# A change to a kernel

A Trainium2 kernel in raw Bass. Each change is traced through the code before it is run; then its result is given, and at the end why.

## The inputs

The reference program's inputs, by name, type and shape:

~~~text
L0_attn_x: float32 [4, 2048, 256]
L0_attn_W_in: float32 [256, 264]
L0_attn_b_in: float32 [264]
L0_attn_W_g: float32 [264, 8]
L0_attn_b_g: float32 [8]
L0_attn_W_out: float32 [264, 256]
L0_attn_b_out: float32 [256]
L0_ffn_wg: float32 [32, 256]
L0_ffn_w1: float32 [32, 256, 256]
L0_ffn_w2: float32 [32, 256, 256]
L0_ffn_w3: float32 [32, 256, 256]
L0_ffn_sw1: float32 [256, 256]
L0_ffn_sw2: float32 [256, 256]
L0_ffn_sw3: float32 [256, 256]
~~~

## The kernel

This version passes the check below. Parts that the changes do not touch are left out, as marked.

~~~python
import concourse.bass as bass
from concourse import mybir
from contextlib import ExitStack
F32 = mybir.dt.float32
F32R = mybir.dt.float32r
BF16 = mybir.dt.bfloat16
I32 = mybir.dt.int32
U32 = mybir.dt.uint32
ALU = mybir.AluOpType
ACT = mybir.ActivationFunctionType
X = mybir.AxisListType.X
P = 128
D = 256
KD = D // P
B, S = 4, 2048
N = B * S
TILES = N // P
GT = 4
GN = GT * P
GROUPS = N // GN
SD = 8
E = 32
# ... lines 23 to 25 left out
CAP = int(1.25 * N * K / E)
PAIR = 2 * P
PAIRS = CAP // PAIR - 1
STRIDE = CAP + PAIR
LOGIT_ROW = 64
GATE_COLS = LOGIT_ROW + E
NORM_CHUNKS = ((0,), (1,), (2, 3), (4, 5, 6, 7), (8, 9, 10, 11), (12, 13, 14, 15))
ROW = D + 1 + E
# ... lines 34 to 38 left out
SLOTS = 4
POOL_ADDS = range(13, CHUNKS - 1, 2)
A_PAIRS = N // PAIR
EPS_LN = 1e-5
EPS_W = 1e-9
# ... lines 44 to 49 stand in the diff
    ctx = ExitStack()
    with ctx:
        def sb(name, shape, dt=F32):
            return ctx.enter_context(nc.sbuf_tensor(name, shape, dt))
# ... lines 54 to 63 left out
        w_hl = [sb(f"w_hl{n}", [P, 6, KD, D], F32R) for n in range(2)]
        raw = sb("raw", [P, 3, KD * D])
        rows = [sb(f"rows{n}", [P, GT, ROW]) for n in range(SLOTS)]
# ... lines 67 to 71 left out
        yw = sb("yw", [P, 2, D])
        ident = sb("ident", [P, P])
        before = sb("before", [P, P], BF16)
        ones = sb("ones", [P, P], BF16)
# ... lines 76 to 85 left out
        rstd = sb("rstd", [P, SLOTS * GT])
        shift = sb("shift", [P, SLOTS * GT])
        logits = sb("logits", [P, GT, E])
        ex = sb("ex", [P, GT, E])
# ... lines 90 to 99 left out
        sel_sum = sb("sel_sum", [P, GT])
        dest_top = sb("dest_top", [P, GT, 8])
        dest_idx = [sb(f"dest_idx{n}", [P, GT, K], U32) for n in range(SLOTS)]
        seen_new = sb("seen_new", [P, E])
# ... lines 104 to 110 stand in the diff
            wch = sb_first("wch", [P, KD, D])
            wcl = sb_first("wcl", [P, KD, D])
            wgh = sb_first("wgh", [P, KD, GATE_COLS])
            wgl = sb_first("wgl", [P, KD, GATE_COLS])
# ... lines 115 to 138 stand in the diff
        def carve(parts, n):
            at[0] += n
            return scratch[0:parts, at[0] - n:at[0]]
        s_win = carve(P, KD * (D + SD)).rearrange("p (k c) -> p k c", k=KD)
# ... lines 143 to 154 left out
        s_norm = [carve(P, SLOTS * GT) for _ in range(3)]
        xt, pb = bank("xt"), bank("pb")
        h1, h3, yb, gb = bank("h1"), bank("h3"), bank("yb"), bank("gb")
        ls = [bank("ls0"), bank("ls1")]
        banks = [xt, pb, h1, h3, yb, gb] + ls
# ... lines 160 to 166 stand in the diff
        setup_loaded = sem("setup_loaded")
        small_loaded = sem("small_loaded")
        bias_moved = sem("bias_moved")
# ... lines 170 to 194 left out
        h3_ready = sem("h3_ready")
# ... lines 196 to 199 left out
        down_ready = sem("down_ready")
# ... lines 201 to 215 left out
        scattered = [sem(f"scattered{n}") for n in range(SLOTS)]
        cnt_ready = sem("cnt_ready")
        count_step = sem("count_step")
        counts_ready = sem("counts_ready")
        zero_ready = sem("zero_ready")
# ... lines 221 to 224 left out
        row_loaded = [sem(f"row_loaded{n}") for n in range(len(row_in))]
        meta_taken = sem("meta_taken")
        y_ready = sem("y_ready")
        added = [sem(f"added{n}") for n in range(PAIRS + 1)]
# ... lines 229 to 253 left out
        def y_buf(c):
# ... lines 255 to 258 left out
        def norm_chunk(g):
            return next(n for n, groups in enumerate(NORM_CHUNKS) if g in groups)
        def norm_cols(chunk):
            groups = NORM_CHUNKS[chunk]
            return slice(groups[0] % SLOTS * GT, (groups[-1] % SLOTS + 1) * GT)
        def norm_column(g):
            return g % SLOTS * GT
        def tile_cols(a, t):
            return a[:, :].rearrange("p (k t c) -> p k t c", k=KD, t=2)[:, :, t, :]
# ... lines 268 to 282 stand in the diff
            def __init__(self, eng, name):
                self.eng, self.pairs, self.fifths = eng, eng.alloc_register(name + "_pair"), \
                    eng.alloc_register(name + "_fifth")
                eng.reg_mov(self.pairs, 0)
                eng.reg_mov(self.fifths, 0)
                self.flags, self.flag = eng.alloc_register(name + "_flags"), eng.alloc_register(name + "_flag")
            def load_flags(self):
                low = self.eng.value_load(flags[0:1, 0:1], min_val=0, max_val=2 ** (E // 2) - 1)
                high = self.eng.value_load(flags[0:1, E // 2:E // 2 + 1], min_val=0, max_val=2 ** (E // 2) - 1)
                self.eng.reg_mov(self.flags, high)
                self.eng.reg_mul(self.flags, self.flags, 2 ** (E // 2))
                self.eng.reg_add(self.flags, self.flags, low)
            def next_flag(self):
                self.eng.reg_alu(self.flag, self.flags, 1, ALU.bitwise_and)
                self.eng.reg_alu(self.flags, self.flags, 1, ALU.logical_shift_right)
                return self.eng.snap(self.flag)
            def now(self):
                return self.eng.snap(self.pairs)
            def fifths_now(self):
                return self.eng.snap(self.fifths)
            def next(self, slot):
                self.eng.reg_add(self.pairs, self.pairs, 1)
                if slot == PAIRS:
                    self.eng.reg_add(self.fifths, self.fifths, 1)
# ... lines 307 to 312 left out
        def _(sp):
            def load_x(g):
                if g >= SLOTS:
                    sp.wait_ge(x_loaded[g % SLOTS], 16 * (g // SLOTS))
                sp.dma_start(x_all[:, GT * g:GT * g + GT, :],
                             x_flat[GN * g:GN * g + GN, :].rearrange("(t p) c -> p t c", p=P)
                             ).then_inc(x_loaded[g % SLOTS], 16)
# ... lines 320 to 322 left out
            sp.dma_start(s_wr, wg).then_inc(wr_loaded, 16)
# ... lines 324 to 329 left out
            with sp.Fori(0, A_PAIRS) as q:
                sp.wait_ge(z_ready, 2 * q + 2)
                sp.dma_start(y_dram[bass.ds(q * PAIR, PAIR), :].rearrange("(t p) c -> p t c", p=P),
                             yw[:, :, :]).then_inc(z_stored, 16)
            def load_raw(e, n):
                sp.wait_ge(wh_ready, 3 * e + 1 + n)
                sp.wait_ge(wl_ready, 3 * e + 1 + n)
                sp.dma_start(raw_view(n), (w1, w3, w2)[n][bass.ds(e, 1), :, :].rearrange("a (k p) n -> p (a k) n", p=P)
                             ).then_inc(raw_loaded[n], 16)
            zeros = sp.alloc_register("sp_zeros")
            sp.reg_mov(zeros, 0)
            def store_zeros(e):
                n = sp.value_load(n_rows[0:1, bass.ds(e, 1)], min_val=0, max_val=CAP)
                stores = sp.value_load(n_zeros[0:1, bass.ds(e, 1)], min_val=1, max_val=PAIRS)
                with sp.Fori(0, stores) as j:
                    row = nc.s_assert_within(e * STRIDE + n + j * PAIR, 0, E * STRIDE - PAIR,
                                             skip_runtime_bounds_check_because="the last store starts before the "
                                             "fifth pair, or there is one store, behind at most CAP rows")
                    sp.dma_start(slot_rows[bass.ds(row, PAIR), :].rearrange("(t p) c -> p t c", p=P),
                                 zero_rows).then_inc(zeros_stored, 16)
                    sp.reg_add(zeros, zeros, 16)
            sp.wait_ge(state_low, A_PAIRS)
            sp.wait_ge(state_high2, A_PAIRS)
# ... lines 353 to 371 stand in the diff
                    sp.wait_ge(xt_ready, this_transposed)
# ... lines 373 to 380 stand in the diff
                    else:
                        load_rows(0, 0, buf)
                with sp.If(fifth > 0):
                    load_rows(e, PAIRS, PAIRS - 1)
                    next_first(PAIRS)
                with sp.If(fifth < 1):
                    next_first(PAIRS - 1)
                if ahead:
                    for n in range(3):
                        if ahead > 1:
                            load_raw(e + 2, n)
# ... lines 392 to 404 stand in the diff
            for _ in range(PAIRS):
                sp.reg_add(taken, taken, 1)
                sp.reg_add(transposed, transposed, 1)
# ... lines 408 to 419 left out
        def _(pool):
            pool.memset(ident[:, :], 0.0).then_inc(consts_ready, 1)
            pool.memset(before[:, :], 0.0).then_inc(consts_ready, 1)
            pool.memset(ones[:, :], 1.0).then_inc(consts_ready, 1)
# ... lines 424 to 437 left out
            for n in range(SLOTS):
                pool.dma_start(primer[0:1, :], wg[n:n + 1, 0:1]).then_inc(scattered[n], 16)
                pool.wait_ge(scattered[n], 16)
            for g in range(GROUPS):
                slot = g % SLOTS
                hold(dispatch_ready, g + 1)
                for t in range(GT):
                    if t == 1:
                        hold(actl_ready, 2 * (2 * g + 2))
                    elif t == 2 and g < GROUPS - 1:
                        hold(h3_ready, 2 * g + 3)
                    elif t == 3 and g < GROUPS - 1:
                        hold(actl_ready, 2 * (2 * g + 3))
                    for k in range(K):
                        pool.indirect_dma_start(
                            slot_rows, bass.IndirectOffsetOnAxis(dest_idx[slot][:, t, k:k + 1], 0),
                            rows[slot][:, t, :], None, bounds_check=slot_bound, oob_is_err=False
                        ).then_inc(scattered[slot], 16)
# ... lines 456 to 484 stand in the diff
            pool.sem_inc(held, 1)
            hold(xh_ready, count.now() + (A_PAIRS + 1))
            hold(xl_ready, count.now() + (A_PAIRS + 1))
            for c in range(CHUNKS):
                pool.dma_start(y_buf(c), y_dram[tail_tokens(c), :].rearrange("(t p) c -> p t c", p=P)
                               ).then_inc(y_loaded[c], 16)
            for c in POOL_ADDS:
                pool.wait_ge(gated, c + 1)
                nc.gpsimd.tensor_tensor(s_all[:, tail_tiles(c), :], s_all[:, tail_tiles(c), :],
                                        x_all[:, tail_tiles(c), :], ALU.add).then_inc(out_ready_pool, 1)
        @block.tensor
        def _(pe):
            mm = nc.tensor.matmul
# ... lines 498 to 527 left out
            mm(ls[0][0:1, 0:D], s_one, s_bout, start=False, stop=True).then_inc(setup_pe, 1)
# ... lines 529 to 534 left out
            def up(p, wts, cols, between=None):
                pe.wait_ge(xh_ready, p + 1)
                pe.wait_ge(xl_ready, p + 1)
                for n, (dst, taken, made) in enumerate(((h1, silu_ready, h1_ready), (h3, act_ready, h3_ready))):
                    if not is_zero(p):
                        pe.wait_ge(taken, p)
                    for m in range(KD):
                        for k in range(KD):
                            out = dst[:, m * PAIR:m * PAIR + PAIR]
                            high = wts[:, 2 * n, k, m * P:m * P + P]
                            low = wts[:, 2 * n + 1, k, m * P:m * P + P]
                            mm(out, high, xh[:, k, cols], start=(k == 0), stop=False)
                            mm(out, low, xh[:, k, cols], start=False, stop=False)
                            ins = mm(out, high, xl[:, k, cols], start=False, stop=(k == KD - 1))
                    ins.then_inc(made, 1)
                    if n == 0 and between is not None:
                        between()
            def down(p, wts, taken):
# ... lines 553 to 555 left out
                for t in range(2):
                    pe.wait_ge(acth_ready, 2 * p + t + 1)
                    pe.wait_ge(actl_ready, 2 * p + t + 1)
                    for k in range(KD):
                        c = k * PAIR + t * P
                        dst = yb[:, t * D:t * D + D]
# ... lines 562 to 564 left out
                ins.then_inc(down_ready, 1)
# ... lines 566 to 577 left out
            def s_inputs(p):
                i = p % 2
                for t in range(2):
                    dst = ls[t]
# ... lines 582 to 588 left out
            def add_states(p, i):
                pe.wait_ge(state_high2, p + 1)
                pe.wait_ge(state_low, p + 1)
                for t in range(2):
                    cols = slice(i * PAIR + t * P, i * PAIR + t * P + P)
                    mm(ls[t][:, 0:D], state_hl[:, cols], wo[:, :], start=False, stop=True).then_inc(ls_ready, 1)
# ... lines 595 to 601 left out
            def gate_inputs(p):
# ... lines 603 to 609 left out
                dst = gb[0:GATE_COLS, 0:PAIR]
# ... lines 611 to 628 left out
            for p in range(A_PAIRS):
                g, i = divmod(p, 2)
                has_next = p < A_PAIRS - 1
# ... lines 632 to 636 left out
                def meanwhile():
                    if has_next:
                        gate_inputs(p + 1)
                    if p > 0:
                        down(p - 1, w_hl[1], [(z_ready, 2 * p - 2)])
# ... lines 642 to 644 left out
                        positions(g)
                up(p, w_hl[1], region(i), meanwhile)
                if has_next:
# ... lines 648 to 654 stand in the diff
                pe.wait_ge(xh_ready, q + A_PAIRS)
                pe.wait_ge(xl_ready, q + A_PAIRS)
                transposes(row_in[buf])
            def down_before(q, wts):
# ... lines 659 to 680 stand in the diff
        def _(sc):
            av = nc.scalar.activation
            n_setup = [0]
# ... lines 684 to 697 left out
            def normalise(g, tiles):
                slot = g % SLOTS
                sc.wait_ge(norm_ready, norm_chunk(g) + 1)
                if g >= SLOTS:
                    sc.wait_ge(scattered[slot], g // SLOTS * SCATTERS + 16)
# ... lines 703 to 724 left out
            def split_high(wts, loads, matrices=range(3)):
                for n in matrices:
                    sc.wait_ge(raw_loaded[n], loads)
                    av(wts[:, 2 * n, :, :], raw_view(n), ACT.Copy).then_inc(wh_ready, 1)
            assert n_setup[0] == SETUP_ACT
            def exps(g):
                sc.wait_ge(centred, g + 1)
                av(ex[:, :, :], ex[:, :, :], ACT.Exp).then_inc(exp_ready, 1)
# ... lines 733 to 736 left out
            def take_logits_t(p):
# ... lines 738 to 740 left out
                av(logits_t[:, :], gb[LOGIT_ROW:GATE_COLS, 0:PAIR], ACT.Copy).then_inc(lt_ready, 1)
# ... lines 742 to 748 left out
            def xhigh(p, cols, wait=None):
                sc.wait_ge(xt_ready, p + 1)
                if wait is not None:
                    sc.wait_ge(*wait)
                av(xh[:, :, cols], xt[:, :].rearrange("p (k t) -> p k t", k=KD), ACT.Copy).then_inc(xh_ready, 1)
            def silu(p):
                sc.wait_ge(h1_ready, p + 1)
                if not is_zero(p):
                    sc.wait_ge(actl_ready, 2 * p)
                av(act[:, :], h1[:, :], ACT.Silu).then_inc(silu_ready, 1)
            def act_high(p):
                sc.wait_ge(act_ready, p + 1)
                if not is_zero(p):
                    sc.wait_ge(down_ready, p)
                for t in range(2):
                    av(tile_cols(acth, t), tile_cols(act, t), ACT.Copy).then_inc(acth_ready, 1)
            def take_z(p):
                sc.wait_ge(down_ready, p + 1)
                if not is_zero(p):
                    sc.wait_ge(z_stored, 16 * p)
                for t in range(2):
                    av(yw[:, t, :], yb[:, t * D:t * D + D], ACT.Copy).then_inc(z_ready, 1)
            def gates(p):
# ... lines 772 to 776 left out
                av(gate, gb[0:SD, 0:PAIR], ACT.Tanh, bias=gate_bias[:, :], scale=0.5).then_inc(tanh_ready, 1)
# ... lines 778 to 796 left out
            for p in range(A_PAIRS):
# ... lines 798 to 813 left out
                if g < GROUPS - 1:
# ... lines 815 to 817 left out
                act_high(p)
            take_z(A_PAIRS - 1)
            split_high(w_hl[0], 32)
# ... lines 821 to 841 stand in the diff
                if c >= len(banks):
                    sc.wait_ge(gated, c + 1 - len(banks))
                av(bank_tiles(c), y_buf(c), ACT.Silu).then_inc(silu_y, 1)
        @block.vector
        def _(ve):
# ... lines 847 to 853 left out
            for values, n in ((g_max, EG), (g_top, 8), (masked, E), (e_top, 8)):
                const(v.memset(values[:, :, n:n + 4], MARKER))
            const(v.memset(wgh[:, :, :].bitcast(F32), 0.0))
            const(v.memset(wgl[:, :, :].bitcast(F32), 0.0))
            const(v.memset(state_hl[0:96, :].bitcast(F32), 0.0))
            const(v.memset(state_hl[96:P, :].bitcast(F32), 1.0))
# ... lines 860 to 865 stand in the diff
                v.memset(pad[:, n:n + 1], 0.0)
            def statistics(g):
                ve.wait_ge(x_loaded[g % SLOTS], g // SLOTS * 16 + 16)
# ... lines 869 to 875 left out
            def variances(chunk):
                cols = norm_cols(chunk)
                ve.wait_ge(mean_ready, (NORM_CHUNKS[chunk][-1] + 1) * GT)
                v.tensor_scalar(sd[:, cols], mean_var[:, cols, 1], EPS_LN, None, ALU.add).then_inc(var_ready, 1)
# ... lines 880 to 882 left out
            def norm_prepare(chunk):
# ... lines 884 to 889 left out
                v.tensor_tensor(newton[:, cols], newton[:, cols], half_var[:, cols], ALU.mult).then_inc(norm_step, 1)
# ... lines 891 to 927 left out
            def split_low(wts, splits, matrices=range(3)):
                for n in matrices:
                    ve.wait_ge(wh_ready, splits + n)
                    v.tensor_tensor(wts[:, 2 * n + 1, :, :], raw_view(n), wts[:, 2 * n, :, :].bitcast(F32),
                                    ALU.subtract).then_inc(wl_ready, 1)
            def xlow(p, cols, wait=None):
                ve.wait_ge(xh_ready, p + 1)
                if wait is not None:
                    ve.wait_ge(*wait)
                v.tensor_tensor(xl[:, :, cols], xt[:, :].rearrange("p (k t) -> p k t", k=KD),
                                xh[:, :, cols].bitcast(F32), ALU.subtract).then_inc(xl_ready, 1)
            def gate_act(p):
                ve.wait_ge(h3_ready, p + 1)
                ve.wait_ge(silu_ready, p + 1)
                v.tensor_tensor(act[:, :], act[:, :], h3[:, :], ALU.mult).then_inc(act_ready, 1)
            def act_low(p):
                if not is_zero(p):
                    ve.wait_ge(down_ready, p)
                for t in range(2):
                    ve.wait_ge(acth_ready, 2 * p + t + 1)
                    v.tensor_tensor(tile_cols(actl, t), tile_cols(act, t), tile_cols(acth, t).bitcast(F32),
                                    ALU.subtract).then_inc(actl_ready, 1)
            def recurrence(p, i, starts):
# ... lines 951 to 959 left out
                before = GN - 1 if i == 0 else PAIR - 1
                v.tensor_tensor_scan(states[:, region(i)], gate, omg, 0.0 if starts else states[:, before:before + 1],
                                     ALU.mult, ALU.add).then_inc(states_ready, 1)
# ... lines 963 to 994 left out
            def mark_best(g, marked, values, best):
                settled(route_step, g * ROUTE_STEPS + step[0])
                for t in range(GT):
                    v.match_replace(marked[:, t, :], best[:, t, :].rearrange("p (a b) -> p a b", b=4)[:, 0::2, :],
                                    values[:, t, :], MARK).then_inc(route_step, 1)
# ... lines 1000 to 1014 left out
            def route_weights(g, slot):
# ... lines 1016 to 1020 left out
                v.tensor_tensor(rows[slot][:, :, WCOL:ROW], sel[:, :, :],
                                over(sel_sum[:, :].unsqueeze(2), [P, GT, E]), ALU.mult).then_inc(route_step, 1)
                step[0] += 1
            def route_place(g):
# ... lines 1025 to 1027 left out
                v.scalar_tensor_tensor(dest[:, :, :], dest[:, :, :], FAR, pos, ALU.mult, ALU.add).then_inc(pos_taken, 1)
                with nc.allow_low_precision(reason="small whole numbers"):
                    route_unlinked(g, v.reduce_sum(seen_new[:, :], chosen[:, :, :].rearrange("p t e -> p e t"), X))
                ve.wait_ge(pos_taken, g + 1)
                route_unlinked(g, v.scalar_tensor_tensor(dest[:, :, :], dest[:, :, :], 1.0, chosen[:, :, :],
                                                         ALU.add, ALU.mult))
            def route_send(g, slot):
                settled(route_step, g * ROUTE_STEPS + step[0])
                for t in range(GT):
                    v.max(dest_top[:, t, :], dest[:, t, :]).then_inc(route_step, 1)
                step[0] += GT
# ... lines 1039 to 1044 stand in the diff
            split_low(w_hl[1], 1)
            norm_prepare(1)
            norm_finish(1)
            recurrence(0, 0, True)
# ... lines 1049 to 1052 left out
            for p in range(A_PAIRS):
                g, i = divmod(p, 2)
                slot = g % SLOTS
                has_next = p < A_PAIRS - 1
                if i == 0 and g in (3, 7, 11):
                    norm_finish(norm_chunk(g + 1))
                if has_next:
                    xlow(p + 1, region(1 - i), (h3_ready, p) if p > 0 else None)
# ... lines 1061 to 1072 left out
                else:
                    route_chosen(g)
                    route_weights(g, slot)
                    if has_next:
                        recurrence(p + 1, 1 - i, g % SLOTS == SLOTS - 1)
                    route_place(g)
                    route_send(g, slot)
                    gate_act(p)
                    if has_next:
                        states_low(p + 1, 1 - i)
                    act_low(p)
                    if g in (0, 1):
                        statistics(5 + 2 * g)
                    elif g in (3, 4, 7, 8):
                        statistics(g + 5)
                    elif g in (5, 9):
                        statistics(g + 6)
                    if g in (1, 5, 9):
                        variances(norm_chunk(g + 3))
                    if g in (0, 2, 6, 10):
# ... lines 1093 to 1099 stand in the diff
            ve.wait_ge(cnt_ready, 1)
            steps = [0]
            def count_link(ins):
                steps[0] += 1
                ins.then_inc(count_step, 1)
                ve.wait_ge(count_step, steps[0])
            count_link(v.tensor_scalar(counts, cnt, float(CAP), None, ALU.min))
            count_link(v.tensor_scalar(n_zeros_f, counts, float(PAIR), 1.0, ALU.is_lt, ALU.add))
            for m in range(2, PAIRS):
# ... lines 1109 to 1115 stand in the diff
            while width < E // 2:
                cols = E - 2 * width + 1
                count_link(v.scalar_tensor_tensor(flags_f[:, 0:cols], flags_f[:, width:width + cols], float(2 ** width),
                                                  flags_f[:, 0:cols], ALU.mult, ALU.add))
                width *= 2
            v.tensor_copy(flags[:, :], flags_f).then_inc(counts_ready, 1)
            split_low(w_hl[0], 4)
            count = PairCounter(ve, "dve")
            def take_meta(q, buf, fills):
                ve.wait_ge(row_loaded[buf], fills * 16)
                v.tensor_copy(meta[:, bass.ds(q % 4, 1), :, :].rearrange("p a t c -> p (a t) c"),
                              row_in[buf][:, :, TOK:ROW]).then_inc(meta_taken, 1)
            def take_y_before(q, e, buf, uses):
                ve.wait_ge(meta_taken, q)
                ve.wait_ge(down_ready, q + A_PAIRS)
                if not is_zero(uses):
                    ve.wait_ge(added[buf], uses)
                for t in range(2):
                    m = meta[:, bass.ds((q + 3) % 4, 1), t, :].rearrange("p a c -> p (a c)")
                    v.tensor_copy(y_idx[:, buf, t:t + 1], m[:, 0:1])
                    v.tensor_scalar(y_out[buf][:, t, :], yb[:, t * D:t * D + D], m[:, bass.ds(e + 1, 1)], None,
                                    ALU.mult).then_inc(y_ready, 1)
            ve.wait_ge(z_stored, 16 * A_PAIRS)
# ... lines 1139 to 1164 stand in the diff
                ve.wait_ge(silu_y, c + 1)
                res = s_all[:, tail_tiles(c), :]
                v.tensor_tensor(res, bank_tiles(c), res, ALU.mult).then_inc(gated, 1)
                if c not in POOL_ADDS:
                    ve.wait_ge(gated, c + 1)
                    v.tensor_tensor(res, res, x_all[:, tail_tiles(c), :], ALU.add).then_inc(out_ready, 1)
# ... lines 1171 to 1175 left out
def kernel(**inputs):
# ... lines 1177 to 1180 left out
    arrays, args = {}, []
    for name in _INS:
        a = np.ascontiguousarray(inputs[name])
        arrays[name] = a
        args.append(nc.dram_tensor(name, a.shape, mybir.dt.from_np(a.dtype), kind="ExternalInput").ap())
# ... lines 1186 to 1189 left out
~~~

## The check

Each version is built for the chip and then run in the instruction-level simulator with its race detector on. The run must end, and the outputs must be finite and agree with the reference within bounds. A version can fail by a data race, a semaphore race, a deadlock, NaN or inf, wrong values, a read of memory that it has not written, or a refusal by the build. The simulator fills memory that was never written with NaN and refuses most reads of bytes that still belong to an earlier tile.

## Change 1, to the kernel above

~~~diff
--- before.py
+++ after.py
@@ -44,6 +44,8 @@
 MARKER = -8.0
 MARK = 8.0
 SCATTERS = 16 * GT * K
+ALL_SCATTERED = 16 + SCATTERS * (GROUPS // SLOTS)
+AHEAD = 3
 NORM_STEPS = 4
 ROUTE_STEPS = 32
 def build(nc, x, w_in, b_in, w_g, b_g, w_out, b_out, wg, w1, w2, w3, sw1, sw2, sw3, out):
@@ -104,7 +106,7 @@
         seen = sb("seen", [P, E], BF16)
         pad = sb("pad", [P, 2])
         warm = sb("warm", [1, 1])
-        primer = sb("primer", [2, 1])
+        primer = sb("primer", [4, 1])
         with ExitStack() as first_phase:
             def sb_first(name, shape, dt=F32R):
                 return first_phase.enter_context(nc.sbuf_tensor(name, shape, dt))
@@ -115,24 +117,26 @@
             logits_t = sb_first("logits_t", [E, PAIR], F32)
             wo = sb_first("wo", [P, D])
             state_hl = sb_first("state_hl", [P, GN])
-        y_more = [sb(f"y_more{n}", [P, 2 * D]) for n in range(2)]
+            seen_two = sb_first("seen_two", [P, GROUPS, 2], BF16)
+        y_more = [sb(f"y_more{n}", [P, 2 * D]) for n in range(PAIRS)]
         meta = sb("meta", [P, 4, 2, 1 + E])
         flags = sb("flags", [1, E], I32)
         n_zeros = sb("n_zeros", [1, E], I32)
         n_rows = sb("n_rows", [1, E], I32)
+        landed = sb("landed", [1, 2 * AHEAD * SLOTS], I32)
         y_idx = sb("y_idx", [P, PAIRS + 1, 2], U32)
         gate, omg, states = raw[0:SD, 0, 0:PAIR], raw[0:SD, 1, 0:PAIR], raw[0:SD, 2, :]
         norm_scratch = [raw[:, 0, PAIR + n * SLOTS * GT:PAIR + (n + 1) * SLOTS * GT] for n in range(3)]
         sel = raw[:, 0, 2 * PAIR - GT * E:].rearrange("p (t e) -> p t e", t=GT)
         dest = raw[:, 1, PAIR:PAIR + GT * E].rearrange("p (t e) -> p t e", t=GT)
         counts, n_zeros_f, n_tmp = (logits[:, n, :] for n in range(3))
+        needed = ex[0:1, :, :].rearrange("p t e -> p (t e)")[:, 0:2 * AHEAD * GROUPS]
+        needed_sum = dest_top[0:1, :, :].rearrange("p t e -> p (t e)")[:, 0:2 * AHEAD * SLOTS]
         has_fifth = seen_new[0:1, :].bitcast(I32)
         flags_f = logits[0:1, 3, :]
         zero_rows = rows[1][:, 0:2, :]
-        row_in = [rows[0][:, 0:2, :], rows[0][:, 2:4, :], rows[2][:, 0:2, :], rows[2][:, 2:4, :], rows[1][:, 2:4, :]]
-        y_flat = [yw[:, :, :].rearrange("p t c -> p (t c)")] \
-            + [rows[3][:, :, :].rearrange("p t c -> p (t c)")[:, n * 2 * D:(n + 1) * 2 * D] for n in range(2)] \
-            + [t[:, :] for t in y_more]
+        row_in = [rows[0][:, 2:4, :], rows[1][:, 2:4, :], rows[2][:, 0:2, :], rows[0][:, 0:2, :], rows[2][:, 2:4, :]]
+        y_flat = [yw[:, :, :].rearrange("p t c -> p (t c)")] + [t[:, :] for t in y_more]
         y_out = [flat.rearrange("p (t c) -> p t c", t=2) for flat in y_flat]
         scratch = s_all[:, :, :].rearrange("p t c -> p (t c)")
         at = [0]
@@ -160,7 +164,7 @@
         def bank_tiles(c):
             return banks[c % len(banks)][:, :].rearrange("p (t c) -> p t c", t=CHUNK)
         pos = pb[:, 0:GT * E].rearrange("p (t e) -> p t e", t=GT)
-        cnt = pb[:, 0:E]
+        cnt, cnt_two = pb[:, 0:E], pb[:, E:E + 2 * (GROUPS - 1)]
         x_loaded = [sem(f"x_loaded{n}") for n in range(SLOTS)]
         win_loaded = sem("win_loaded")
         wr_loaded = sem("wr_loaded")
@@ -268,15 +272,27 @@
         def region(i):
             return slice(i * PAIR, i * PAIR + PAIR)
         def expert_loop(eng, section):
-            section(0, 0, True)
-            with eng.Fori(0, E // 2 - 1) as i:
-                section(i * 2 + 1, 1, False)
-                section(i * 2 + 2, 0, False)
-            section(E - 1, 1, False)
+            with eng.Fori(0, E // 2 - 2) as i:
+                section(i * 2 + 2, 0)
+                section(i * 2 + 3, 1)
+            section(E - 2, 0)
+            section(E - 1, 1)
+        class Body:
+            def __init__(self, e, next_buf, next_fill, prev_e, y_buf, y_uses):
+                self.e, self.w_slot, self.next_buf, self.next_fill = e, e % 2, next_buf, next_fill
+                self.prev_e, self.y_buf, self.y_uses = prev_e, y_buf, y_uses
+        first_three = (Body(0, 0, 1, None, None, 0), Body(0, 1, 1, 0, 1, 0), Body(0, 2, 1, 0, 2, 0))
+        next_two = (Body(1, 3, 2, 0, 3, 0), Body(1, 0, 2, 1, 4, 0))
+        fourth_of_0 = Body(0, 1, 2, 1, 0, 0)
+        third_of_1, fourth_of_1 = Body(1, 2, 2, 0, 1, 32), Body(1, 3, 3, 1, 2, 32)
+        def fifth_of(e, fifths):
+            return Body(e, PAIRS, fifths + 1, e, PAIRS, fifth_adds(fifths))
         def next_fills(e, slot):
             return e + 1 + (slot == PAIRS - 1)
         def adds_done(e, slot):
             return 32 * e + 16 * (slot == 0)
+        def fifth_adds(fifths):
+            return 32 * fifths + 48
         def adds_before(e, slot):
             return adds_done(e - (slot == 0), slot)
         class PairCounter:
@@ -353,19 +369,22 @@
             sp.wait_ge(dispatch_ready, GROUPS)
             for n in range(3):
                 load_raw(0, n)
-            sp.wait_ge(counts_ready, 1)
-            sp.wait_ge(zero_ready, 1)
-            store_zeros(0)
-            for n in range(SLOTS):
-                sp.wait_ge(scattered[n], 16 + SCATTERS * (GROUPS // SLOTS))
             taken, transposed = sp.alloc_register("sp_taken"), sp.alloc_register("sp_transposed")
             sp.reg_mov(taken, 0)
             sp.reg_mov(transposed, A_PAIRS)
-            def load_rows(e, j, buf, free=True, zeros_too=False):
+            def rows_landed(e, j):
+                first = (e * AHEAD + j) * SLOTS
+                return [sp.value_load(landed[0:1, first + n:first + n + 1], min_val=16 + SCATTERS * (n == 0),
+                                      max_val=ALL_SCATTERED) for n in range(SLOTS)]
+            def load_rows(e, j, buf, free=True, zeros_too=False, by_group=False):
                 if free:
                     sp.reg_add(taken, taken, 1)
                     sp.reg_add(transposed, transposed, 1)
                 this_taken, this_transposed, stored = sp.snap(taken), sp.snap(transposed), sp.snap(zeros)
+                if by_group:
+                    values = rows_landed(e, j)
+                    for n in range(SLOTS):
+                        sp.wait_ge(scattered[n], values[n])
                 if zeros_too:
                     sp.wait_ge(zeros_stored, stored)
                 if free:
@@ -373,8 +392,10 @@
                     sp.wait_ge(meta_taken, this_taken)
                 sp.dma_start(row_in[buf], slot_rows[bass.ds(e * STRIDE + j * PAIR, PAIR), :]
                              .rearrange("(t p) c -> p t c", p=P)).then_inc(row_loaded[buf], 16)
+            def is_fifth(e):
+                return sp.value_load(has_fifth[0:1, bass.ds(e, 1)], min_val=0, max_val=1)
             def section(e, ahead):
-                fifth = sp.value_load(has_fifth[0:1, bass.ds(e, 1)], min_val=0, max_val=1)
+                fifth = is_fifth(e)
                 def next_first(buf):
                     if ahead:
                         load_rows(e + 1, 0, buf, zeros_too=True)
@@ -392,13 +413,37 @@
                             if n == 0:
                                 store_zeros(e + 2)
                         load_rows(e + 1, n + 1, n)
-            load_rows(0, 0, PAIRS - 1, False, zeros_too=True)
-            for n in range(3):
-                load_rows(0, n + 1, n, False)
+            sp.wait_ge(counts_ready, 1)
+            sp.wait_ge(zero_ready, 1)
+            store_zeros(0)
+            sp.wait_ge(counts_ready, 2)
+            sp.wait_ge(scattered[0], ALL_SCATTERED)
+            load_rows(0, 0, 3, False, zeros_too=True, by_group=True)
+            load_rows(0, 1, 0, False, by_group=True)
             for n in range(3):
                 load_raw(1, n)
             store_zeros(1)
-            with sp.Fori(0, E - 2) as e:
+            sp.wait_ge(scattered[1], ALL_SCATTERED)
+            load_rows(0, 2, 1, False, by_group=True)
+            sp.wait_ge(scattered[2], ALL_SCATTERED)
+            load_rows(1, 0, 2, False, zeros_too=True, by_group=True)
+            load_rows(1, 1, 3, by_group=True)
+            for n in range(3):
+                load_raw(2, n)
+            store_zeros(2)
+            for n in range(SLOTS):
+                sp.wait_ge(scattered[n], ALL_SCATTERED)
+            load_rows(0, 3, 0)
+            sp.wait_ge(counts_ready, 3)
+            fifth = is_fifth(0)
+            with sp.If(fifth > 0):
+                load_rows(0, PAIRS, 1)
+                load_rows(1, 2, PAIRS)
+            with sp.If(fifth < 1):
+                load_rows(1, 2, 1)
+            load_rows(1, 3, 2)
+            section(1, 2)
+            with sp.Fori(2, E - 2) as e:
                 section(e, 2)
             section(E - 2, 1)
             section(E - 1, 0)
@@ -456,29 +501,47 @@
             pool.wait_ge(z_stored, 16 * A_PAIRS)
             pool.dma_start(primer[0:1, :], wg[0:1, 0:1]).then_inc(added[PAIRS], 16)
             pool.dma_start(primer[1:2, :], wg[0:1, 0:1]).then_inc(added[0], 16)
+            pool.dma_start(primer[2:3, :], wg[0:1, 0:1]).then_inc(added[3], 16)
+            pool.dma_start(primer[3:4, :], wg[0:1, 0:1]).then_inc(added[3], 16)
             count = PairCounter(pool, "pool")
-            def add_pair(slot):
+            def add_pair(buf, fifth=False):
                 p = count.now()
-                buf = slot
                 for t in range(2):
                     hold(y_ready, 2 * p + t + 3)
                     pool.indirect_dma_start(
                         y_dram, bass.IndirectOffsetOnAxis(y_idx[:, buf, t:t + 1], 0), y_out[buf][:, t, :], None,
                         bounds_check=token_bound, oob_is_err=False, compute_op=ALU.add).then_inc(added[buf], 16)
-                count.next(slot)
+                count.next(PAIRS if fifth else 0)
             def all_added(e):
                 for slot in range(PAIRS):
                     pool.wait_ge(added[slot], adds_done(e, slot))
-                pool.wait_ge(added[PAIRS], 32 * count.fifths_now() + 16)
-            def section(e, w_slot, is_first):
+                pool.wait_ge(added[PAIRS], fifth_adds(count.fifths_now()))
+            def section(e, w_slot):
                 def body(slot):
-                    if not (is_first and slot == 0):
-                        add_pair(slot)
-                    if slot == 0 and not is_first:
+                    add_pair(slot, slot == PAIRS)
+                    if slot == 0:
                         all_added(e)
                 slots(pool, count, body)
-            pool.wait_ge(counts_ready, 1)
+            pool.wait_ge(counts_ready, 3)
             count.load_flags()
+            count.next(0)
+            for body in first_three[1:] + next_two[:1]:
+                add_pair(body.y_buf)
+            pool.wait_ge(added[1], 32)
+            pool.wait_ge(added[2], 32)
+            pool.wait_ge(added[3], 64)
+            add_pair(next_two[1].y_buf)
+            add_pair(fourth_of_0.y_buf)
+            pool.wait_ge(added[PAIRS], fifth_adds(0))
+            pool.wait_ge(added[0], 48)
+            with pool.If(count.next_flag() > 0):
+                add_pair(PAIRS, True)
+            add_pair(third_of_1.y_buf)
+            pool.wait_ge(added[PAIRS], fifth_adds(count.fifths_now()))
+            pool.wait_ge(added[1], 64)
+            add_pair(fourth_of_1.y_buf)
+            with pool.If(count.next_flag() > 0):
+                add_pair(PAIRS, True)
             expert_loop(pool, section)
             add_pair(0)
             all_added(E)
@@ -648,7 +711,9 @@
                     s_inputs(p + 1)
             down(A_PAIRS - 1, w_hl[1], [(z_ready, 2 * A_PAIRS - 2)])
             pe.wait_ge(seen_ready, GROUPS + 1)
-            mm(cnt, ones[:, :], seen[:, :], start=True, stop=True).then_inc(cnt_ready, 1)
+            mm(cnt, ones[:, :], seen[:, :], start=True, stop=True)
+            mm(cnt_two, ones[:, :], seen_two[:, 1:GROUPS, :].rearrange("p g e -> p (g e)"),
+               start=True, stop=True).then_inc(cnt_ready, 1)
             count = PairCounter(pe, "pe")
             def look_ahead(q, buf, fills):
                 pe.wait_ge(row_loaded[buf], fills * 16)
@@ -659,22 +724,40 @@
                 down(q + (A_PAIRS - 1), wts, [(y_ready, q * 2)])
             look_ahead(0, PAIRS - 1, 1)
             pe.wait_ge(z_ready, 2 * A_PAIRS)
-            pe.wait_ge(counts_ready, 1)
+            pe.wait_ge(counts_ready, 3)
             count.load_flags()
-            def section(e, w_slot, is_first):
-                def body(slot):
-                    q = count.now()
-                    fills = count.fifths_now() + 1 if slot == PAIRS else next_fills(e, slot)
-                    up(q + A_PAIRS, w_hl[w_slot], bass.ds((q % 2) * PAIR, PAIR),
-                       lambda: look_ahead(q + 1, slot, fills))
-                    if slot > 0:
-                        down_before(q, w_hl[w_slot])
-                    elif not is_first:
-                        down_before(q, w_hl[1 - w_slot])
-                    count.next(slot)
+            def pair(w_slot, next_buf, next_fill, w_before):
+                q = count.now()
+                up(q + A_PAIRS, w_hl[w_slot], bass.ds((q % 2) * PAIR, PAIR),
+                   lambda: look_ahead(q + 1, next_buf, next_fill))
+                if w_before is not None:
+                    down_before(q, w_hl[w_before])
+            def head_pair(body, slot=0):
+                pair(body.w_slot, body.next_buf, body.next_fill, None if body.prev_e is None else body.prev_e % 2)
+                count.next(slot)
+            def splits_ready(e):
                 pe.wait_ge(wh_ready, e * 3 + 6)
                 pe.wait_ge(wl_ready, e * 3 + 6)
+            def section(e, w_slot):
+                def body(slot):
+                    pair(w_slot, slot, count.fifths_now() + 1 if slot == PAIRS else next_fills(e, slot),
+                         w_slot if slot > 0 else 1 - w_slot)
+                    count.next(slot)
+                splits_ready(e)
                 slots(pe, count, body)
+            splits_ready(0)
+            for body in first_three:
+                head_pair(body)
+            splits_ready(1)
+            for body in next_two:
+                head_pair(body)
+            head_pair(fourth_of_0)
+            with pe.If(count.next_flag() > 0):
+                head_pair(fifth_of(0, count.fifths_now()), PAIRS)
+            head_pair(third_of_1)
+            head_pair(fourth_of_1)
+            with pe.If(count.next_flag() > 0):
+                head_pair(fifth_of(1, count.fifths_now()), PAIRS)
             expert_loop(pe, section)
             down_before(count.now(), w_hl[1])
         @block.scalar
@@ -821,21 +904,36 @@
             av(warm[:, :], iota_f[0:1, 0:1], ACT.Silu)
             count = PairCounter(sc, "act")
             xhigh(A_PAIRS, region(0), (h3_ready, A_PAIRS - 1))
-            sc.wait_ge(counts_ready, 1)
+            sc.wait_ge(counts_ready, 3)
             count.load_flags()
-            def section(e, w_slot, is_first):
+            def pair(splits=(), w_next=None, loads=None, after_down=False, slot=0):
+                q = count.now()
+                p = q + A_PAIRS
+                silu(p)
+                xhigh(p + 1, bass.ds(((q + 1) % 2) * PAIR, PAIR), (h3_ready, p))
+                act_high(p)
+                if after_down:
+                    sc.wait_ge(down_ready, p)
+                if splits:
+                    split_high(w_hl[w_next], loads, splits)
+                count.next(slot)
+            def section(e, w_slot):
                 def body(slot):
-                    q = count.now()
-                    p = q + A_PAIRS
-                    silu(p)
-                    xhigh(p + 1, bass.ds(((q + 1) % 2) * PAIR, PAIR), (h3_ready, p))
-                    act_high(p)
                     if slot < 3 and not (isinstance(e, int) and e == E - 1):
-                        if slot == 0:
-                            sc.wait_ge(down_ready, p)
-                        split_high(w_hl[1 - w_slot], e * 16 + 48, (slot,))
-                    count.next(slot)
+                        pair((slot,), 1 - w_slot, e * 16 + 48, slot == 0, slot)
+                    else:
+                        pair(slot=slot)
                 slots(sc, count, body)
+            for n in range(3):
+                pair((n,), 1, 48, n == 0)
+            for _ in range(3):
+                pair()
+            with sc.If(count.next_flag() > 0):
+                pair(slot=PAIRS)
+            pair((0, 1), 0, 64, True)
+            pair((2,), 0, 64)
+            with sc.If(count.next_flag() > 0):
+                pair(slot=PAIRS)
             expert_loop(sc, section)
             for c in range(CHUNKS):
                 sc.wait_ge(y_loaded[c], 16)
@@ -860,6 +958,7 @@
             ve.wait_ge(consts_ready, 9)
             const(v.tensor_copy(first_row[:, :], first_row_f[0:1, :]))
             assert n_const[0] == DVE_CONSTS
+            v.memset(seen_two[:, 0, :], 0.0)
             v.memset(seen[:, :], 0.0).then_inc(seen_ready, 1)
             def settled(sm, value, n=0):
                 ve.wait_ge(sm, value)
@@ -1039,6 +1138,8 @@
                 ve.wait_ge(route_step, g * ROUTE_STEPS + step[0])
                 v.tensor_scalar(dest_idx[slot][:, :, :], dest_top[:, :, 0:K], -1.0, None, ALU.add
                                 ).then_inc(dispatch_ready, 1)
+                if g < GROUPS - 1:
+                    v.tensor_tensor(seen_two[:, g + 1, :], seen_two[:, g, :], seen_new[:, 0:2], ALU.add)
                 v.tensor_tensor(seen[:, :], seen[:, :], seen_new[:, :], ALU.add).then_inc(seen_ready, 1)
                 assert step[0] == ROUTE_STEPS, step[0]
             xlow(0, region(0))
@@ -1093,7 +1194,7 @@
                         norm_prepare(norm_chunk(g + 2))
                     if g == 0:
                         norm_finish(2)
-            ve.wait_ge(scattered[1], 16 + SCATTERS * (GROUPS // SLOTS))
+            ve.wait_ge(scattered[1], ALL_SCATTERED)
             v.memset(rows[1][:, 0:2, 0:TOK], 0.0)
             v.memset(rows[1][:, 0:2, WCOL:ROW], 0.0)
             v.memset(rows[1][:, 0:2, TOK:TOK + 1], FAR).then_inc(zero_ready, 1)
@@ -1109,7 +1210,15 @@
                 count_link(v.tensor_scalar(n_tmp, counts, float(PAIR * m), None, ALU.is_lt))
                 count_link(v.tensor_tensor(n_zeros_f, n_zeros_f, n_tmp, ALU.add))
             count_link(v.tensor_copy(n_rows[:, :], counts[0:1, :]))
-            count_link(v.tensor_copy(n_zeros[:, :], n_zeros_f[0:1, :]))
+            v.tensor_copy(n_zeros[:, :], n_zeros_f[0:1, :]).then_inc(counts_ready, 1)
+            count_link(v.memset(needed, 1.0))
+            for j in range(AHEAD):
+                dst = needed.rearrange("p (e j g) -> p j e g", e=2, j=AHEAD)[:, j, :, 1:GROUPS]
+                count_link(v.tensor_scalar(dst, cnt_two[0:1, :].rearrange("p (g e) -> p e g", e=2),
+                                           float(PAIR * (j + 1)), None, ALU.is_lt))
+            count_link(v.reduce_sum(needed_sum.rearrange("p (j n) -> p j n", n=SLOTS),
+                                    needed.rearrange("p (j m n) -> p j n m", m=GROUPS // SLOTS, n=SLOTS), X))
+            v.tensor_scalar(landed[:, :], needed_sum, float(SCATTERS), 16.0, ALU.mult, ALU.add).then_inc(counts_ready, 1)
             count_link(v.tensor_scalar(flags_f, counts[0:1, :], float(PAIR * PAIRS), None, ALU.is_gt))
             count_link(v.tensor_copy(has_fifth, flags_f))
             width = 1
@@ -1139,26 +1248,47 @@
             v.memset(pad[:, 0:1], 0.0).then_inc(y_ready, 2)
             take_meta(0, PAIRS - 1, 1)
             xlow(A_PAIRS, region(0), (h3_ready, A_PAIRS - 1))
-            ve.wait_ge(counts_ready, 1)
+            ve.wait_ge(counts_ready, 3)
             count.load_flags()
-            def section(e, w_slot, is_first):
+            def pair(next_buf, next_fill, before, splits=(), w_next=None, split=None, after_down=False, slot=0):
+                q = count.now()
+                p = q + A_PAIRS
+                take_meta(q + 1, next_buf, next_fill)
+                xlow(p + 1, bass.ds(((q + 1) % 2) * PAIR, PAIR), (h3_ready, p))
+                gate_act(p)
+                act_low(p)
+                if before is not None:
+                    take_y_before(q, *before)
+                if after_down:
+                    ve.wait_ge(down_ready, p)
+                if splits:
+                    split_low(w_hl[w_next], split, splits)
+                count.next(slot)
+            def head_pair(body, **more):
+                pair(body.next_buf, body.next_fill,
+                     None if body.prev_e is None else (body.prev_e, body.y_buf, body.y_uses), **more)
+            def section(e, w_slot):
                 def body(slot):
-                    q = count.now()
-                    p = q + A_PAIRS
                     fifths = count.fifths_now()
-                    take_meta(q + 1, slot, fifths + 1 if slot == PAIRS else next_fills(e, slot))
-                    xlow(p + 1, bass.ds(((q + 1) % 2) * PAIR, PAIR), (h3_ready, p))
-                    gate_act(p)
-                    act_low(p)
-                    if not (is_first and slot == 0):
-                        take_y_before(q, e - 1 if slot == 0 else e, slot,
-                                      fifths * 32 + 16 if slot == PAIRS else adds_before(e, slot))
+                    args = (slot, fifths + 1 if slot == PAIRS else next_fills(e, slot),
+                            (e - 1 if slot == 0 else e, slot,
+                             fifth_adds(fifths) if slot == PAIRS else adds_before(e, slot)))
                     if slot < 3 and not (isinstance(e, int) and e == E - 1):
-                        if slot == 0:
-                            ve.wait_ge(down_ready, p)
-                        split_low(w_hl[1 - w_slot], e * 3 + 7, (slot,))
-                    count.next(slot)
+                        pair(*args, splits=(slot,), w_next=1 - w_slot, split=e * 3 + 7, after_down=slot == 0, slot=slot)
+                    else:
+                        pair(*args, slot=slot)
                 slots(ve, count, body)
+            for n in range(3):
+                head_pair(first_three[n], splits=(n,), w_next=1, split=7, after_down=n == 0)
+            for body in next_two:
+                head_pair(body)
+            head_pair(fourth_of_0)
+            with ve.If(count.next_flag() > 0):
+                head_pair(fifth_of(0, count.fifths_now()), slot=PAIRS)
+            head_pair(third_of_1, splits=(0, 1), w_next=0, split=10, after_down=True)
+            head_pair(fourth_of_1, splits=(2,), w_next=0, split=10)
+            with ve.If(count.next_flag() > 0):
+                head_pair(fifth_of(1, count.fifths_now()), slot=PAIRS)
             expert_loop(ve, section)
             take_y_before(count.now(), E - 1, 0, adds_before(E, 0))
             for c in range(CHUNKS):
~~~

### Trace

1. The diff, hunk by hunk.
 - Constants `ALL_SCATTERED` and `AHEAD`. `primer` grows to 4 partitions.
 - `seen_two` joins the first-phase memory. `y_more` goes from 2 to `PAIRS` buffers, and `landed` is new.
 - `needed` lies over `ex`, `needed_sum` over `dest_top`. `row_in` is permuted, and `y_flat` leaves `rows[3]`.
 - `cnt_two` takes PSUM columns of `pb`.
 - `expert_loop` starts at expert 2. `Body` records describe experts 0 and 1, and `fifth_adds` is new.
 - SP: waits per group on `scattered`, and a new load order.
 - Pool: two more primers on `added[3]`, `add_pair(buf, fifth)`, `count.next(0)`, and a written-out head.
 - PE: a second count matmul, `pair`, and a head. ACT and DVE: `pair` and heads.
 - DVE: `seen_two` sums, the `landed` computation, and `counts_ready` raised to 3.

2. Constants. The phases fit K=4: SCATTERS = 16·4·4 = 256, CAP = 1280, PAIRS = 4, ALL_SCATTERED = 16+256·4 = 1040. K itself is left out; `CAP = int(1.25 * N * K / E)` with a single "fifth" pair agrees with it.

3. Does the reused first-phase memory clash? From `wch` on, the first phase takes 2048+2048+768+768+1024+1024+2048 = 9728 bytes, then `seen_two` 64, giving 9792. The later set is 8192+1056+128·3+96+40 = 9768. Growth of the peak is 64 bytes. `landed` covers the end of `state_hl` and `y_idx` covers `seen_two`. Both are written after DVE has waited on `cnt_ready`, which the last count matmul raises. The Trainium skill's TensorE page says matmuls complete in program order, so the PE reads are over. Closed.

4. Who writes `seen_two`? `v.memset(seen_two[:, 0, :], 0.0)` writes index 0; groups 0 to 14 write indices 1 to 15. PE reads `1:GROUPS` after `seen_ready` reaches 17, raised by the op after each write on the same DVE queue. Counts per partition are at most 64, exact in bf16. `cnt_two` is `pb` columns 32 to 61. Its start clears the written-bits of the bank, but neither matmul accumulates afterwards, so `cnt` keeps its data.

5. Is `landed` right? `needed[e,j,g+1]` is 1 where the count through group g is below 256(j+1), and column 0 is 1. The sum over m of group 4m+n counts the groups of slot n; times 256 plus 16 is the semaphore value. The least value for slot 0 is 272, as `min_val` says. Group g+4 cannot scatter until `normalise` has seen `scattered[slot]` at `(g + 4) // SLOTS * SCATTERS + 16`, so a later group cannot fill an earlier group's count. `needed` and `needed_sum` are linked by `count_step`; the operands are [1,2,15] and [1,6,4,4]. SP reads `landed` after `counts_ready` 2. Closed.

6. Row buffers. Pair 0 is buf 3 fill 1; next come (0,1) buf 0 fill 1, (0,2) buf 1 fill 1, (1,0) buf 2 fill 1, (1,1) buf 3 fill 2, (0,3) buf 0 fill 2. Then buf 1 fill 2 is (0,4) or (1,2), as the flag says; (1,3) is buf 2 fill 2, and buf 3 fill 3 comes from `section(1, 2)`. The SP order gives the same. Expert 2 begins with `next_fills(2, 0)` = 3 on buf 0, whose third load is (2,1). Each first load into `rows[0]`, `rows[1]`, `rows[2]` follows that slot's 1040.

7. `added` counts before expert 2. Buf 0: 16+32 = 48 = `adds_done(1, 0)`. Bufs 1 and 2: 64. Buf 3: 32 from primers plus 32 = 64. Buf 4: 16+32 plus 32 per fifth, equal to `fifth_adds`. All agree with `adds_before` and `all_added`.

8. The pool's pair counter. Question: does `count.next(0)` before the first add keep `p` right? Previously the only advance on the pool was inside `add_pair` (`count.next(slot)`), and the first section skipped `add_pair` at slot 0. The first add therefore had p = 0 and held `y_ready` at 2·0+t+3 = 3, then 4.

9. `y_ready` on DVE: `v.memset(pad[:, 0:1], 0.0).then_inc(y_ready, 2)` gives 2, and each `take_y_before` adds 2. PE's `[(y_ready, q * 2)]` confirms the start of 2: before the down result of q=2 is written, take q=1 must have brought it to 4. So the first output is ready at 3 and 4, exactly the old hold values.

10. Now `count.next(0)` makes p = 1 at the first `add_pair`, so it holds for 5 and 6, the output of the following pair. Each later add is also one pair late. Does that block in the middle? The take that follows always uses another y buffer: heads 1,2,3,4,0, then 4 or 1, then 2. Its required adds are older than the held one, so the lag alone passes.

11. The end. Let T be the number of expert pairs. DVE makes T-1 takes in head and loop plus one final take, so `y_ready` ends at 2+2T. The pool makes T adds. In the old code the last p is T-1, needing at most 2(T-1)+1+3 = 2T+2, which is met exactly. In the new code the last p is T, needing 2T+3 and 2T+4. Nothing raises `y_ready` further.

12. Cross-check on a second semaphore: after the last add, `hold(xh_ready, count.now() + (A_PAIRS + 1))`. ACT raises `xh_ready` A_PAIRS times in the first phase, once before the loop and T times in the loop, A_PAIRS+1+T in all. The old counter ends at T, an exact match; the new one ends at T+1 and asks one too many. `hold` itself is left out, but `hold(dispatch_ready, g + 1)` fits a plain wait for the given value.

13. Could `slots`, left out, count too? PE, ACT and DVE bodies each call `count.next(slot)` themselves under the same `slots`, so it does not advance pairs.

14. Weighing. Memory reuse, group waits, fills and add counts close. The pool's counter is one high on every schedule. The final `add_pair(0)` should wait for a `y_ready` value never reached; the y loads behind it are not issued, ACT waits on `y_loaded[0]`, and the run should hang.

Verdict before the run: it deadlocks (chance of passing: 5 in 100).

### Result

The version deadlocked.

~~~text
DeadlockException: Deadlock detected!
simulate(): machine quiescent with 25 timeline(s) still parked — deadlock:
  core 0 I-10464: parked on SemWait { wait: SyncWait { sync_type: semaphore, id: 182, ant_name: Some("y_loaded0"), wait_mode: sem_ge_imm, wait_value: Some(16), wait_reg: None }, receive_overhead_ns: 8 }
  core 0 I-1063: parked on SemWait { wait: SyncWait { sync_type: semaphore, id: 216, ant_name: Some("out_ready"), wait_mode: sem_ge_imm, wait_value: Some(1), wait_reg: None }, receive_overhead_ns: 0 }
  core 0 I-15316: parked on SemWait { wait: SyncWait { sync_type: semaphore, id: 214, ant_name: Some("silu_y"), wait_mode: sem_ge_imm, wait_value: Some(1), wait_reg: None }, receive_overhead_ns: 7 }
[cut]
~~~

## Trying a fix

Steps 8 to 11 found it: the pool's `count.next(0)` makes its last hold unreachable. The message shows the consequences: waits for `y_loaded0` at 16, `silu_y` at 1 and `out_ready` at 1; the pool's own line is probably cut. Removing that advance restores the numbering.

~~~diff
--- before.py
+++ after.py
@@ -525,5 +525,4 @@
             pool.wait_ge(counts_ready, 3)
             count.load_flags()
-            count.next(0)
             for body in first_three[1:] + next_two[:1]:
                 add_pair(body.y_buf)
~~~

The first add again holds for 3 and 4, the last for 2T+1 and 2T+2, and the closing `xh_ready` hold asks for T+A_PAIRS+1, the count that is reached. Flags and fifth counts are untouched, and the printed buffer orders agree. The adds now start one pair earlier, so a race in the reordered head could still appear. Chance of passing: 87 in 100.

The patched version passed the check.

The pass confirms the cause: with that advance gone, every hold of the pool is reached. The patch cures the fault and gives up nothing of the change: the group waits, the reordered head and the `seen_two` sums stay, and each add again waits for its own pair's output. No printed line shows another place to mend. That the pool's own parked wait is among the cut lines stays a guess. The patched version was not run on a chip.

## Why change 1 failed

The rule is the code's own: a wait above the final total of its semaphore never ends, so a counter that sets wait values must fit the offsets of its waits: with `2 * p + t + 3` kept as it is, the pool's counter may advance only once for each pair that it adds. In the passing kernel only `add_pair` advanced the pool's counter, and the first section skipped `add_pair` at slot 0, which kept the first add at p = 0. By the code a chip would hang too (not run); the Trainium skill's page on debugging hangs lists unsatisfiable semaphore waits as a cause.

The trace in hindsight. The trace's forecast was right. Steps 8 to 11 decided it, and their arithmetic holds. Recounted, the other sums hold too: 9728, 9792 and 9768 bytes, 1040 for a slot, 48 and 64 for `added`, and A_PAIRS + 1 + T for `xh_ready`. The message fits step 10: ACT and DVE were parked in the tail loop, so the lag did not block earlier. The pass of the patched version shows that the reused memory, `landed` and the fills satisfy the check. Step 2 takes K from a left-out line; steps 12 and 13 infer the left-out `hold` and `slots`, which the result supports.

To carry over. When a loop's special first trip is written out by hand, check for each engine whether that trip advanced its counter before, then compare the last wait value with the total of all increments.
